# A change to a kernel

A Trainium2 kernel in raw Bass. Each change is traced through the code before it is run; then its result is given, and at the end why.

## The inputs

From the reference program:

~~~python
kernel_name = 'mk_lm_tower_d1_tok_ids2048_r4_351864'
~~~

The reference program's inputs, by name, type and shape:

~~~text
x: int32 [1, 2048]
L0_tok_emb_table: float32 [128, 512]
L0_tok_norm_weight: float32 [512]
L0_tok_proj_weight: float32 [512, 512]
L0_attn_Wq: float32 [16, 512, 32]
L0_attn_bq: float32 [16, 32]
L0_attn_Wk: float32 [16, 512, 32]
L0_attn_bk: float32 [16, 32]
L0_attn_Wv: float32 [16, 512, 32]
L0_attn_bv: float32 [16, 32]
L0_attn_Wo: float32 [512, 512]
L0_attn_bo: float32 [512]
L0_ffn_gate_w: float32 [512, 8]
L0_ffn_up_w: float32 [512, 2048]
L0_ffn_down_w: float32 [2048, 512]
L0_ffn_expert_weight: float32 [512, 512]
L0_ffn_ln_gamma: float32 [512]
L0_ffn_ln_beta: float32 [512]
~~~

## The kernel

This version passes the check below. Parts that the changes do not touch are left out, as marked.

~~~python
import concourse.bass as bass
from concourse import mybir
from contextlib import ExitStack
F32 = mybir.dt.float32
F16 = mybir.dt.float16
I32 = mybir.dt.int32
ALU = mybir.AluOpType
ACT = mybir.ActivationFunctionType
AX = mybir.AxisListType
ABSMAX = bass.bass_isa.ReduceOp.absmax
P = 128
SEQ = 2048
DM = 512
KC = DM // P
HEADS = 16
HD = DM // HEADS
INTER = 2048
IC = INTER // P
NEXP = 8
GT = 512
GROUPS = SEQ // GT
TILES = GT // P
HQ = HEADS // 4
UNITS = HQ * TILES
UBUF = 4
RING = 3
EXPERT_BANK = (0, 1, 0, 0)
# ... lines 28 to 33 stand in the diff
EPS_LN = 1e-5
def tower(nc, ids_col, emb, norm_w, proj_t, wq, wk, wv, bq, bk, bv, wo, bo, up, down, expert, gate, gamma, beta, out):
    ctx = ExitStack()
    with ctx:
        def sb(name, shape, dt):
            return ctx.enter_context(nc.sbuf_tensor(name, shape, dt))
        def sem(name):
            return ctx.enter_context(nc.semaphore(name))
        wo_hl = sb("wo_hl", [P, 2, KC, DM], F16)
        up_hl = sb("up_hl", [P, 2, KC, INTER], F16)
        ex_hl = sb("ex_hl", [P, 2, KC, DM], F16)
        dn_hl = sb("dn_hl", [P, 2, IC, DM], F16)
# ... lines 46 to 49 left out
        lnc = sb("lnc", [P, SEQ // P, P], F32)
        val = sb("val", [P, DM], F32)
        prob = sb("prob", [P, UBUF, 4, P], F32)
        probT = sb("probT", [P, 2, 4, GT], F32)
        yt_hl = sb("yt_hl", [P, 2, HQ, GT], F16)
        rawu = sb("rawu", [P, KC * INTER], F32)
        tokr = rawu[:, 0:1024].rearrange("p (b n) -> p b n", b=2)
        xrow = rawu[:, 1024:2048].rearrange("p (b n) -> p b n", b=2)
        h1 = rawu[:, 2048:4096].rearrange("p (j n) -> p j n", j=TILES)
        h1b = rawu[:, 4096:6144].rearrange("p (j n) -> p j n", j=TILES)
        xt_hl = rawu[:, 6144:8192].bitcast(F16).rearrange("p (a k t) -> p a k t", a=2, k=KC)
        rawd = sb("rawd", [P, IC * DM], F32)
# ... lines 62 to 65 left out
        sq_hl = rawd[:, 5120:5120 + RING * DM].bitcast(F16).rearrange("p (b a n) -> p b a n", b=RING, a=2)
        gam = rawd[:, 5120 + RING * DM:5120 + RING * DM + DM]
# ... lines 68 to 78 stand in the diff
        colT = pflat[:, 2 * DM:3 * DM].rearrange("p (k v) -> p k v", k=KC)
        kT = pflat[:, 3 * DM:4 * DM].rearrange("p (k v) -> p k v", k=KC)
# ... lines 81 to 87 stand in the diff
        identh = sflat[:, 3 * DM + 2 * P:3 * DM + 2 * P + P // 2].bitcast(F16)
        ident = sb("ident", [P, P], F32)
        tri = sb("tri", [P, P], F16)
        ones = sb("ones", [P, P], F16)
        lnb = sb("lnb", [P, 2], F32)
# ... lines 93 to 97 left out
        mxs = sb("mxs", [P, 4], F32)
# ... lines 99 to 103 left out
        inv = sb("inv", [P, 8], F32)
        scl = sb("scl", [P, 8], F32)
        kap = sb("kap", [P, 4], F32)
# ... lines 107 to 119 left out
        vex = sb("vex", [P, TILES], F32)
        rsx = sb("rsx", [P, TILES], F32)
# ... lines 122 to 128 left out
        SC, TK, VL, WO, EX, GA, UP, DN = range(8)
        KO, KE, KY = range(3)
        bank = [ctx.enter_context(nc.psum_tensor(f"bank{i}", [P, 512], F32)) for i in range(8)]
        psY, psU, psS, psT = bank[0:4], bank[4:6], bank[6], bank[7]
        ld = {n: sem("ld_" + n) for n in ("idc", "emb", "nw", "proj", "wq", "wk", "wv", "bqk", "bv", "bo",
                                          "wo", "up0", "up1", "up2", "up3", "gate", "ex", "dn", "gam")}
        s_iota, s_pool0, s_dve, s_act = sem("s_iota"), sem("s_pool0"), sem("s_dve"), sem("s_act")
        s_ohr, s_cnt, s_lnraw, s_unseen, s_lnc = (sem(n) for n in ("s_ohr", "s_cnt", "s_lnraw", "s_unseen", "s_lnc"))
# ... lines 137 to 143 stand in the diff
            "s_whi", "s_wlo", "s_uphi", "s_uplo", "s_dnhi", "s_dnlo"))
        s_scored, s_added, s_max, s_exp, s_rec, s_norm, s_trn, s_pt = (sem(n) for n in (
            "s_scored", "s_added", "s_max", "s_exp", "s_rec", "s_norm", "s_trn", "s_pt"))
        s_pv, s_yh, s_yl = sem("s_pv"), sem("s_yh"), sem("s_yl")
        s_tg, s_wo, s_tokr, s_h1, s_bn, s_agg, s_ve, s_rs, s_x, s_xt, s_xh, s_xl, s_h1b = (sem(n) for n in (
            "s_tg", "s_wo", "s_tokr", "s_h1", "s_bn", "s_agg", "s_ve", "s_rs", "s_x", "s_xt", "s_xh", "s_xl", "s_h1b"))
        s_gate, s_top, s_rout, s_up, s_relu, s_sq, s_sh, s_sl, s_dn, s_ex, s_moe = (sem(n) for n in (
# ... lines 151 to 154 left out
        def need(eng, s, value):
            if isinstance(value, int) and value <= 0:
                return
            eng.wait_ge(s, value)
# ... lines 159 to 162 left out
        def _(sp):
            for b in range(2):
                sp.sem_inc(s_out[b], 16)
            def load(dst, src, name):
                sp.dma_start(dst, src).then_inc(ld[name], 16)
            load(row, emb, "emb")
# ... lines 169 to 174 stand in the diff
            load(wk_sb, wk.rearrange("(k p) n -> p k n", p=P), "wk")
# ... lines 176 to 182 stand in the diff
            load(rawg[:, :, :], gate.rearrange("(k p) n -> p k n", p=P), "gate")
            load(rawd[:, :].rearrange("p (k n) -> p k n", k=IC), down.rearrange("(k p) n -> p k n", p=P), "dn")
# ... lines 185 to 196 left out
        def _(pool):
# ... lines 198 to 211 left out
            def rsqrt(dst, src, n):
                return nc.gpsimd.tensor_tensor(dst, src, half[:, 0:n], ALU.pow)
# ... lines 214 to 228 stand in the diff
            pool.wait_ge(s_ssw, 2)
            nc.gpsimd.partition_all_reduce(amw[:, :], ssw[:, :], P, ABSMAX).then_inc(s_amw, 1)
            pool.wait_ge(s_amw, 2)
# ... lines 232 to 237 stand in the diff
            nc.gpsimd.tensor_tensor(ams[:, 0:2], ams[:, 0:2], ams[:, 2:4], ALU.add).then_inc(s_ams, 1)
            pool.wait_ge(s_ams, 2)
# ... lines 240 to 254 stand in the diff
                pool.wait_ge(s_zn, g * TILES + j + 1)
                nc.gpsimd.tensor_tensor(y[:, j], y[:, j], gam, ALU.mult).then_inc(s_zg, 1)
# ... lines 257 to 263 stand in the diff
                row_plus_beta(j, 0)
            with pool.Fori(0, GROUPS - 1) as g:
# ... lines 266 to 278 left out
        def _(act):
            def copy(dst, src, scale=None):
                if scale is None:
                    return nc.scalar.copy(dst, src)
                return nc.scalar.activation(dst, src, ACT.Copy, scale=scale)
            act.wait_ge(s_rowT, 1)
# ... lines 285 to 327 stand in the diff
                act.wait_ge(ld["dn"], 16)
                nc.scalar.activation(dn_hl[:, 1, 4 * k:4 * k + 4].rearrange("p k n -> p (k n)"),
                                     rawd[:, k * 2048:(k + 1) * 2048], ACT.Square,
                                     accum_out=ssq[:, k:k + 1]).then_inc(s_ssq, 1)
            def exps(u, g):
                act.wait_ge(s_max, g * UNITS + u + 1)
                for h in range(4):
# ... lines 335 to 343 stand in the diff
                copy(probT[:, q % 2, :, j * P:(j + 1) * P],
                     ps[:, :].rearrange("p (h t) -> p h t", h=4)).then_inc(s_pt, 1)
            def evac_y(q, g):
                act.wait_ge(s_pv, g * HQ + q + 1)
                copy(yt_hl[:, 0, q], psT[:, :]).then_inc(s_yh, 1)
            def token_rows(j, g, ps=psS):
                act.wait_ge(s_tg, g * TILES + j + 1)
# ... lines 351 to 360 stand in the diff
                                     scale=2.0 ** -(XSHIFT + RSHIFT)).then_inc(s_relu, 1)
                act.wait_ge(s_relu, g * IC + i + 1)
# ... lines 363 to 368 left out
                copy(sq_hl[:, i % RING, 0], sqr[:, i % 2]).then_inc(s_sh, 1)
            def shared_norm(j, g):
                act.wait_ge(s_nb, g + 1)
# ... lines 372 to 402 stand in the diff
                    square(i, g)
# ... lines 404 to 408 left out
                evac_probs(UNITS - 1, g + 1)
# ... lines 410 to 420 stand in the diff
                square(i, GROUPS - 1)
        @block.vector
        def _(dve):
            chain = [0]
            def link(ins):
                chain[0] += 1
                ins.then_inc(s_dve, 1)
                dve.wait_ge(s_dve, chain[0])
            def largest(col, src, ax):
                return nc.vector.tensor_reduce(mx[:, col:col + 1], src, ax, ALU.max, apply_absolute_value=True)
# ... lines 431 to 434 left out
            def scales(a, b, n):
                dve.wait_ge(s_am, n)
                link(nc.vector.tensor_scalar(p2[:, a:b], am[:, a:b], 2.0 ** -100, 2.0 ** 100, ALU.max, ALU.min))
                link(nc.vector.tensor_scalar(p2[:, a:b].bitcast(I32), p2[:, a:b].bitcast(I32), 0x7F800000, None,
                                             ALU.bitwise_and))
                link(nc.vector.tensor_scalar(inv[:, a:b], p2[:, a:b], 2.0 ** -TOP, None, ALU.mult))
                link(nc.vector.tensor_scalar(scl[:, a:b].bitcast(I32), p2[:, a:b].bitcast(I32), 0x7F800000, None,
                                             ALU.bitwise_xor))
                link(nc.vector.tensor_scalar(scl[:, a:b], scl[:, a:b], 2.0 ** (TOP - 1), None, ALU.mult))
                nc.vector.tensor_scalar(p2[:, a:b], scl[:, a:b], 1.0, None, ALU.mult).then_inc(s_scl, 1)
# ... lines 445 to 455 left out
            nc.vector.tensor_scalar(stat[:, 0, 0:1], stat[:, 0, 3:4], 1.0 / DM, EPS_RMS, ALU.mult,
                                    ALU.add).then_inc(s_var0, 1)
            dve.wait_ge(ld["nw"], 16)
            dve.wait_ge(s_rs0, 1)
# ... lines 460 to 465 stand in the diff
            nc.vector.tensor_scalar(stat[:, 0, 1:2], stat[:, 0, 3:4], 1.0 / DM, EPS_RMS, ALU.mult,
                                    ALU.add).then_inc(s_var0, 1)
# ... lines 468 to 478 left out
            link(largest(TK, tok[:, :], AX.X))
# ... lines 480 to 504 stand in the diff
            nc.vector.tensor_tensor(val[:, :], psT[:, :], bv_sb, ALU.add).then_inc(s_vsum, 1)
            dve.wait_ge(s_vsum, 1)
            link(largest(VL, val[:, :], AX.X))
            dve.wait_ge(s_tab, 1)
# ... lines 509 to 532 stand in the diff
                link(nc.vector.tensor_scalar(kap[:, KY:KY + 1], kap[:, KY:KY + 1], kap[:, KY:KY + 1], inv[:, DN:DN + 1],
# ... lines 534 to 545 stand in the diff
                    prob[:, u % UBUF], ps[:, :].rearrange("p (h v) -> p h v", h=4), inv[:, SC:SC + 1],
                    lnc[:, bass.ds(tile, 1), :].broadcast_to([P, 4, P]), ALU.mult, ALU.add).then_inc(s_added, 1)
                dve.wait_ge(s_added, g * UNITS + u + 1)
                nc.vector.tensor_reduce(nmax[:, u % UBUF], prob[:, u % UBUF], AX.X, ALU.max, negate=True).then_inc(s_max, 1)
            def normalise(u, g):
                dve.wait_ge(s_exp, g * UNITS + u + 1)
                nc.vector.reciprocal(rinv[:, u % UBUF], rsum[:, u % UBUF]).then_inc(s_rec, 1)
                dve.wait_ge(s_rec, g * UNITS + u + 1)
                nc.vector.tensor_tensor(prob[:, u % UBUF], prob[:, u % UBUF],
                                        rinv[:, u % UBUF].unsqueeze(2).broadcast_to([P, 4, P]), ALU.mult).then_inc(s_norm, 1)
# ... lines 556 to 561 stand in the diff
                need(dve, s_h1b, g * TILES)
                nc.vector.scalar_tensor_tensor(h1[:, j], ps[:, :], kap[:, KO:KO + 1], tokr[:, j % 2], ALU.mult,
                                               ALU.add).then_inc(s_h1, 1)
                dve.wait_ge(s_h1, g * TILES + j + 1)
                nc.vector.bn_stats(bnx[:, j], h1[:, j]).then_inc(s_bn, 1)
                dve.wait_ge(s_bn, g * TILES + j + 1)
                carry_wait()
                nc.vector.bn_aggr(mvx[:, j], bnx[:, j]).then_inc(s_agg, 1)
                dve.wait_ge(s_agg, g * TILES + j + 1)
                nc.vector.tensor_scalar(vex[:, j:j + 1], mvx[:, j, 1:2], EPS_LN, 2.0 ** (-2 * XSHIFT), ALU.add,
                                        ALU.mult).then_inc(s_ve, 1)
            def layer_norm(j, g):
                dve.wait_ge(s_rs, g * TILES + j + 1)
                if j >= 2:
# ... lines 576 to 585 stand in the diff
                carry_wait()
# ... lines 587 to 620 left out
            def last_rows(j, g):
# ... lines 622 to 628 left out
                dve.wait_ge(s_out[j % 2], g * (8 * TILES) + (j // 2 + 1) * 16)
# ... lines 630 to 667 stand in the diff
                    if i > 0:
# ... lines 669 to 680 left out
                residual(1, g + 1)
# ... lines 682 to 698 stand in the diff
                low_square(i, GROUPS - 1)
# ... lines 700 to 704 left out
        def _(pe):
            mm = nc.tensor.matmul
            def split_product(dst, stat_hl, mov_hl, n, steps, start=True, stop=True):
                for k in range(steps):
                    for a, b in ((0, 0), (0, 1), (1, 0)):
                        last = mm(dst, stat_hl(a, k), mov_hl(b, k), start=start and k == 0 and a == b,
# ... lines 711 to 721 stand in the diff
                for k in range(KC):
# ... lines 723 to 734 left out
            for j in range(SEQ // P):
                c = slice((j % 8) * P, (j % 8 + 1) * P)
# ... lines 737 to 742 stand in the diff
            for i, w in enumerate((wq_sb, wk_sb)):
                pe.wait_ge(ld["wq" if i == 0 else "wk"], 16)
# ... lines 745 to 749 left out
            pe.wait_ge(ld["wv"], 16)
            for k in range(KC):
# ... lines 752 to 810 stand in the diff
                last.then_inc(s_tg, 1)
# ... lines 812 to 823 stand in the diff
                pe.wait_ge(s_tokr, (g + 1) * TILES)
# ... lines 825 to 845 left out
            def expert_product(j, g, ps=None):
# ... lines 847 to 853 left out
                split_product((ps or psU[EXPERT_BANK[j]])[:, :], lambda a, k: xt_hl[:, a, k, c], lambda b, k: ex_hl[:, b, k], DM,
                              KC).then_inc(s_ex, 1)
# ... lines 856 to 879 stand in the diff
                gate_logits(g)
# ... lines 881 to 897 left out
                down_tile(0, IC - 1, g).then_inc(s_dt, 1)
# ... lines 899 to 912 stand in the diff
                if i == 0:
                    pe.wait_ge(s_rout, GROUPS)
# ... lines 915 to 949 left out
~~~

## The check

Each version is built for the chip and then run in the instruction-level simulator with its race detector on. The run must end, and the outputs must be finite and agree with the reference within bounds. A version can fail by a data race, a semaphore race, a deadlock, NaN or inf, wrong values, a read of memory that it has not written, or a refusal by the build. The simulator fills memory that was never written with NaN and refuses most reads of bytes that still belong to an earlier tile. The race detector takes semaphore waits and drains, with what follows from them, as order. Queue order serves between TensorE's matmuls and transposes, except in the row-tile case below; on another engine it does not order a compute instruction's write after an earlier compute instruction's read, whatever the distance. It also counts as data races, when nothing orders them, two engines on one PSUM bank and 32-partition quadrant, reads included; two matmuls from different row tiles of one tiling mode into one bank and quadrant; and two Pool instructions in which different Q7 cores both read or both write the same 16 partitions, the cores being counted from each operand's start partition. A wait on an engine's compute instruction covers its earlier compute instructions. Most reads of SBUF or PSUM bytes last written under another tensor's name are refused, padding included.

## Change 1, to the kernel above

~~~diff
--- before.py
+++ after.py
@@ -28,6 +28,7 @@
 TOP = 14
 XSHIFT = 11
 RSHIFT = 17
+UP_SCALED, DN_SCALED = 2, 2
 TINY = 1e-18
 UNSEEN = 1e28
 EPS_RMS = 1e-6
@@ -68,11 +69,14 @@
         bet = rawd[:, 5120 + RING * DM + DM:5120 + RING * DM + 2 * DM]
         raww = yt_hl[:, :, :, :].rearrange("p a k n -> p (a k n)").bitcast(F32).rearrange("p (k n) -> p k n", k=KC)
         rawe = probT[:, 1]
+        probT0 = probT[:, 0].rearrange("p h t -> p (h t)").rearrange("p (b h t) -> p b h t", b=UBUF, h=4)
         wflat = dn_hl[:, :, :, :].rearrange("p a k n -> p (a k n)").bitcast(F32).rearrange("p (w k n) -> p w k n", w=4, k=KC)
         pj_sb, wq_sb, wk_sb, wv_sb = (wflat[:, i] for i in range(4))
         exf = ex_hl[:, :, :, :].rearrange("p a k n -> p (a k n)")
         ohr = exf[:, 0:2048].rearrange("p (j v) -> p j v", v=P)
-        unseen = exf[:, 2048:3072].bitcast(F32)
+        ohr_sum = exf[:, 2048:3072].rearrange("p (b n) -> p b n", b=2)
+        bv_sb = exf[:, 3072:4096].bitcast(F32)
+        unseen = probT[:, 0]
         pflat = prob[:, :, :, :].rearrange("p b j v -> p (b j v)")
         row = pflat[:, 0:DM]
         nrm = pflat[:, DM:2 * DM]
@@ -81,7 +85,6 @@
         tok = sb("tok", [P, DM], F32)
         sflat = sc_hl[:, :, :, :].rearrange("p a h v -> p (a h v)").bitcast(F32)
         bo_sb = sflat[:, 0:DM]
-        bv_sb = sflat[:, DM:2 * DM]
         qT = sflat[:, 2 * DM:3 * DM].rearrange("p (k v) -> p k v", k=KC)
         iota_v = sflat[:, 3 * DM:3 * DM + P]
         iota_vi = sflat[:, 3 * DM + P:3 * DM + 2 * P].bitcast(I32)
@@ -137,7 +140,7 @@
         s_var0, s_rs0, s_row, s_rowT, s_colT, s_proj, s_psb = (sem(n) for n in (
             "s_var0", "s_rs0", "s_row", "s_rowT", "s_colT", "s_proj", "s_psb"))
         s_qkv, s_qk, s_tab, s_ohT, s_oht = sem("s_qkv"), sem("s_qk"), sem("s_tab"), sem("s_ohT"), sem("s_oht")
-        s_vsum, s_ssq, s_ams, s_ssw, s_amw = (sem(n) for n in ("s_vsum", "s_ssq", "s_ams", "s_ssw", "s_amw"))
+        s_tsum, s_upsc, s_dnsc, s_vsum, s_ssq, s_ams, s_ssw, s_amw = (sem(n) for n in ("s_tsum", "s_upsc", "s_dnsc", "s_vsum", "s_ssq", "s_ams", "s_ssw", "s_amw"))
         s_mx, s_am, s_scl = sem("s_mx"), sem("s_am"), sem("s_scl")
         s_hi, s_lo, s_val = sem("s_hi"), sem("s_lo"), sem("s_val")
         s_whi, s_wlo, s_uphi, s_uplo, s_dnhi, s_dnlo = (sem(n) for n in (
@@ -169,6 +172,8 @@
             load(idc[:, :].bitcast(I32), ids_col, "idc")
             load(nrm, norm_w.partition_broadcast(P), "nw")
             load(pj_sb, proj_t.rearrange("(k p) n -> p k n", p=P), "proj")
+            for k in range(2):
+                load(rawu[:, k * INTER:(k + 1) * INTER], up[k * P:(k + 1) * P, :], f"up{k}")
             load(wq_sb, wq.rearrange("(k p) n -> p k n", p=P), "wq")
             load(bqk[:, 0], bq, "bqk")
             load(bqk[:, 1], bk, "bqk")
@@ -176,7 +181,7 @@
             load(wv_sb, wv.rearrange("(k p) n -> p k n", p=P), "wv")
             load(bv_sb, bv.partition_broadcast(P), "bv")
             load(bo_sb, bo.partition_broadcast(P), "bo")
-            for k in range(KC):
+            for k in range(2, KC):
                 load(rawu[:, k * INTER:(k + 1) * INTER], up[k * P:(k + 1) * P, :], f"up{k}")
             load(raww, wo.rearrange("(k p) n -> p k n", p=P), "wo")
             load(rawe, expert.rearrange("(k p) n -> p k n", p=P), "ex")
@@ -214,15 +219,26 @@
             def all_largest(dst, src, n):
                 pool.wait_ge(s_mx, n)
                 nc.gpsimd.partition_all_reduce(dst, src, P, ABSMAX).then_inc(s_am, 1)
-            for i in range(3):
+            def token_norm(i):
                 pool.wait_ge(s_var0, i + 1)
                 rsqrt(stat[:, 1, i:i + 1], stat[:, 0, i:i + 1], 1).then_inc(s_rs0, 1)
+            token_norm(0)
+            pool.wait_ge(s_ohr, 1)
+            tiles = [ohr[:, 4 * b:4 * b + 4, :].rearrange("p j v -> p (j v)") for b in range(3)]
+            nc.gpsimd.tensor_tensor(ohr_sum[:, 0], tiles[0], tiles[1], ALU.add).then_inc(s_tsum, 1)
+            pool.wait_ge(s_tsum, 1)
+            nc.gpsimd.tensor_tensor(ohr_sum[:, 1], ohr_sum[:, 0], tiles[2], ALU.add).then_inc(s_tsum, 1)
+            token_norm(1)
+            token_norm(2)
             all_largest(am[:, UP:UP + 1], mx[:, UP:UP + 1], 1)
             all_largest(am[:, SC:VL + 1], mx[:, SC:VL + 1], 2)
             def up_low(k):
+                raw = rawu[:, k * INTER:(k + 1) * INTER]
                 pool.wait_ge(s_uphi, k + 1)
-                nc.gpsimd.tensor_tensor(up_hl[:, 1, k], rawu[:, k * INTER:(k + 1) * INTER], up_hl[:, 0, k],
-                                        ALU.subtract).then_inc(s_uplo, 1)
+                if k >= UP_SCALED:
+                    nc.gpsimd.tensor_tensor(raw, raw, scl[:, UP:UP + 1].broadcast_to([P, INTER]), ALU.mult).then_inc(s_upsc, 1)
+                    pool.wait_ge(s_upsc, k - UP_SCALED + 1)
+                nc.gpsimd.tensor_tensor(up_hl[:, 1, k], raw, up_hl[:, 0, k], ALU.subtract).then_inc(s_uplo, 1)
             up_low(0)
             pool.wait_ge(s_mx, 3)
             nc.gpsimd.partition_all_reduce(am[:, GA:GA + 1], mx[:, GA:GA + 1], P, ABSMAX).then_inc(s_amw, 1)
@@ -232,6 +248,10 @@
             nc.gpsimd.tensor_tensor(am[:, WO:EX + 1], amw[:, :], root[:, 0:2], ALU.pow).then_inc(s_am, 1)
             for k in range(1, KC):
                 up_low(k)
+            def row_norm(j, g):
+                pool.wait_ge(s_ve, g * TILES + j + 1)
+                rsqrt(rsx[:, j:j + 1], vex[:, j:j + 1], 1).then_inc(s_rs, 1)
+            row_norm(0, 0)
             pool.wait_ge(s_ssq, 4)
             nc.gpsimd.partition_all_reduce(ams[:, :], ssq[:, :], P, ABSMAX).then_inc(s_ams, 1)
             pool.wait_ge(s_ams, 1)
@@ -240,15 +260,24 @@
             nc.gpsimd.tensor_tensor(ams[:, 0:1], ams[:, 0:1], ams[:, 1:2], ALU.add).then_inc(s_ams, 1)
             pool.wait_ge(s_ams, 3)
             nc.gpsimd.tensor_tensor(am[:, DN:DN + 1], ams[:, 0:1], root[:, 0:1], ALU.pow).then_inc(s_am, 1)
-            for k in range(4):
+            def down_low(k):
+                raw = rawd[:, k * 2048:(k + 1) * 2048]
                 pool.wait_ge(s_dnhi, k + 1)
-                nc.gpsimd.tensor_tensor(dn_hl[:, 1, 4 * k:4 * k + 4],
-                                        rawd[:, k * 2048:(k + 1) * 2048].rearrange("p (k n) -> p k n", k=4),
+                if k >= DN_SCALED:
+                    nc.gpsimd.tensor_tensor(raw, raw, scl[:, DN:DN + 1].broadcast_to([P, INTER]), ALU.mult).then_inc(s_dnsc, 1)
+                    pool.wait_ge(s_dnsc, k - DN_SCALED + 1)
+                nc.gpsimd.tensor_tensor(dn_hl[:, 1, 4 * k:4 * k + 4], raw.rearrange("p (k n) -> p k n", k=4),
                                         dn_hl[:, 0, 4 * k:4 * k + 4], ALU.subtract).then_inc(s_dnlo, 1)
+            down_low(0)
+            row_norm(1, 0)
+            down_low(1)
+            row_norm(2, 0)
+            down_low(2)
+            down_low(3)
+            row_norm(3, 0)
             def row_norms(g):
                 for j in range(TILES):
-                    pool.wait_ge(s_ve, g * TILES + j + 1)
-                    rsqrt(rsx[:, j:j + 1], vex[:, j:j + 1], 1).then_inc(s_rs, 1)
+                    row_norm(j, g)
             def row_plus_beta(j, g):
                 nc.gpsimd.tensor_tensor(h1b[:, j], h1[:, j], bet, ALU.add).then_inc(s_h1b, 1)
             def finish(j, g):
@@ -257,7 +286,6 @@
                 pool.wait_ge(s_zg, g * TILES + j + 1)
                 pool.wait_ge(s_out[j % 2], g * (8 * TILES) + (j // 2 + 1) * 16)
                 nc.gpsimd.tensor_tensor(fin[:, j % 2], y[:, j], h1b[:, j], ALU.add).then_inc(s_fin, 1)
-            row_norms(0)
             pool.wait_ge(ld["gam"], 32)
             pool.wait_ge(s_h1, TILES)
             for j in range(TILES):
@@ -285,43 +313,52 @@
             copy(colT, psS[:, :]).then_inc(s_colT, 1)
             act.wait_ge(s_proj, 1)
             copy(tok[:, :], psT[:, :]).then_inc(s_psb, 1)
-            def ln_counts(b, src):
-                dst = lnc[:, 4 * b:4 * b + 4, :].rearrange("p j v -> p (j v)")
+            def ln_counts(b):
                 act.wait_ge(s_cnt, b + 1)
-                nc.scalar.activation(dst, src[:, :], ACT.Ln, bias=lnb[:, 0:1]).then_inc(s_lnraw, 1)
+                nc.scalar.activation(lnc[:, 4 * b:4 * b + 4, :].rearrange("p j v -> p (j v)"), bank[b][:, :], ACT.Ln,
+                                     bias=lnb[:, 0:1]).then_inc(s_lnraw, 1)
+            def push_down(b):
                 act.wait_ge(s_lnraw, b + 1)
-                need(act, s_lnc, b)
-                nc.scalar.activation(unseen, dst, ACT.Relu, bias=lnb[:, 1:2], scale=-UNSEEN).then_inc(s_unseen, 1)
-            ln_counts(0, bank[0])
-            ln_counts(1, bank[1])
+                nc.scalar.activation(unseen[:, b], lnc[:, 4 * b:4 * b + 4, :].rearrange("p j v -> p (j v)"), ACT.Relu,
+                                     bias=lnb[:, 1:2], scale=-UNSEEN).then_inc(s_unseen, 1)
+            ln_counts(0)
+            ln_counts(1)
             for b in range(2):
                 act.wait_ge(s_ohT, b + 1)
                 copy(oht[:, b * 1024:(b + 1) * 1024], psU[b][:, :].bitcast(F16)).then_inc(s_oht, 1)
+            push_down(0)
             act.wait_ge(s_rowT, 2)
             copy(colT, psS[:, :]).then_inc(s_colT, 1)
-            for n, (w, l) in enumerate(((raww, "wo"), (rawe, "ex"))):
+            for b in range(2, GROUPS):
+                ln_counts(b)
+            for b in range(1, GROUPS):
+                push_down(b)
+            def row_squares(n, w, l):
                 act.wait_ge(ld[l], 16)
                 nc.scalar.activation(up_hl[:, 1, n], w.rearrange("p k n -> p (k n)"), ACT.Square,
                                      accum_out=ssw[:, n:n + 1]).then_inc(s_ssw, 1)
             def up_high(k):
                 act.wait_ge(s_scl, 1)
+                last = copy(up_hl[:, 0, k], rawu[:, k * INTER:(k + 1) * INTER], scl[:, UP:UP + 1])
+                if k >= UP_SCALED:
+                    last.then_inc(s_uphi, 1)
+            def up_scaled(k):
                 raw = rawu[:, k * INTER:(k + 1) * INTER]
-                copy(up_hl[:, 0, k], raw, scl[:, UP:UP + 1])
                 copy(raw, raw, scl[:, UP:UP + 1]).then_inc(s_uphi, 1)
-            for k in range(3):
-                up_high(k)
+            row_squares(0, raww, "wo")
+            up_high(0)
+            up_scaled(0)
             act.wait_ge(s_scl, 2)
             for j in range(4):
                 copy(sc_hl[:, 0].rearrange("p (c j) v -> p c j v", j=4)[:, :, j, :],
                      bank[j][:, :].rearrange("p (c v) -> p c v", v=P), scl[:, SC:SC + 1]).then_inc(s_hi, 1)
             copy(tk_hl[:, 0], tok[:, :], scl[:, TK:TK + 1]).then_inc(s_hi, 1)
-            ln_counts(2, psS)
-            ln_counts(3, psT)
+            row_squares(1, rawe, "ex")
             def output_high():
                 act.wait_ge(s_scl, 3)
                 copy(wo_hl[:, 0], raww, scl[:, WO:WO + 1]).then_inc(s_whi, 1)
             def expert_high():
-                act.wait_ge(s_lnc, 4)
+                act.wait_ge(s_vsum, 1)
                 copy(ex_hl[:, 0], rawe, scl[:, EX:EX + 1]).then_inc(s_whi, 1)
                 copy(gt_hl[:, 0], rawg[:, :, :], scl[:, GA:GA + 1]).then_inc(s_whi, 1)
             def down_squares(k):
@@ -335,9 +372,16 @@
                     last = nc.scalar.activation(prob[:, u % UBUF, h, :], prob[:, u % UBUF, h, :], ACT.Exp,
                                                 bias=nmax[:, u % UBUF, h:h + 1], accum_out=rsum[:, u % UBUF, h:h + 1])
                 last.then_inc(s_exp, 1)
-            def evac_probs(u, g, bank_of=None):
+            def evac_probs_alone(u):
+                act.wait_ge(s_trn, u + 1)
+                copy(probT0[:, u % UBUF], psU[u % 2][:, :].rearrange("p (h t) -> p h t", h=4)).then_inc(s_pt, 1)
+            def evac_y_alone(j):
+                act.wait_ge(s_pv, j + 1)
+                act.wait_ge(s_wlo, 1)
+                copy(yt_hl[:, 0, :, j * P:(j + 1) * P], (psT, psY[3])[j % 2][:, :].rearrange("p (q t) -> p q t", q=HQ)).then_inc(s_yh, 1)
+            def evac_probs(u, g):
                 q, j = u // TILES, u % TILES
-                ps = psT if bank_of is None else bank_of
+                ps = psT
                 act.wait_ge(s_trn, g * UNITS + u + 1)
                 if q >= 2 and j == 0:
                     act.wait_ge(s_pv, g * HQ + q - 1)
@@ -351,10 +395,10 @@
                 if j >= 2:
                     act.wait_ge(s_h1, g * TILES + j - 1)
                 copy(tokr[:, j % 2], ps[:, :], inv[:, TK:TK + 1]).then_inc(s_tokr, 1)
-            def split_x(j, g, b):
+            def split_x(j, g, ps):
                 act.wait_ge(s_xt, g * TILES + j + 1)
                 copy(xt_hl[:, 0, :, j * P:(j + 1) * P],
-                     psU[b][:, :].rearrange("p (k t) -> p k t", k=KC)).then_inc(s_xh, 1)
+                     ps[:, :].rearrange("p (k t) -> p k t", k=KC)).then_inc(s_xh, 1)
             def square(i, g):
                 act.wait_ge(s_up, g * IC + i + 1)
                 nc.scalar.activation(relu[:, i % 2], psU[i % 2][:, :], ACT.Relu,
@@ -372,31 +416,36 @@
                 nc.scalar.activation(y[:, j], y[:, j], ACT.Identity, scale=rsy[:, j:j + 1],
                                      bias=nbias[:, j:j + 1]).then_inc(s_zn, 1)
             exps(0, 0)
-            up_high(3)
             exps(1, 0)
             for u in range(UNITS):
                 if u < UNITS - 2:
                     exps(u + 2, 0)
-                if u == 4:
-                    act.wait_ge(s_wlo, 3)
-                if u % TILES == 0 and u > 0:
-                    evac_y(u // TILES - 1, 0)
-                evac_probs(u, 0, psU[u % 2])
+                evac_probs_alone(u)
+                j, step = u // HQ - 1, u % HQ
+                if step == 0 and j >= 1:
+                    act.wait_ge(s_uplo, KC)
+                    split_x(j - 1, 0, psS)
+                if step == 0 and j >= 0:
+                    evac_y_alone(j)
+                if step == 2 and j >= 0:
+                    act.wait_ge(s_uplo, 1)
+                    token_rows(j, 0)
                 if u == 0:
+                    up_high(1)
+                if u == 1:
                     output_high()
-                if u == 1:
+                if u == 2:
+                    up_scaled(1)
+                if u in (3, 4):
+                    up_high(u - 1)
+                if u == 5:
                     expert_high()
-                if u in (5, 6, 7, 8):
-                    down_squares(u - 5)
-            evac_y(HQ - 1, 0)
-            act.wait_ge(s_uplo, KC)
-            for j in range(3):
-                token_rows(j, 0, psY[j % 2])
-            split_x(0, 0, 1)
-            token_rows(3, 0, psY[1])
-            split_x(1, 0, 1)
-            split_x(2, 0, 1)
-            split_x(3, 0, 0)
+                if u in (6, 7, 8, 9):
+                    down_squares(u - 6)
+            evac_y_alone(TILES - 1)
+            split_x(TILES - 2, 0, psS)
+            token_rows(TILES - 1, 0)
+            split_x(TILES - 1, 0, psU[0])
             act.wait_ge(s_dnlo, 4)
             with act.Fori(0, GROUPS - 1) as g:
                 for i in range(IC):
@@ -410,11 +459,11 @@
                 evac_y(HQ - 1, g + 1)
                 for j in range(3):
                     token_rows(j, g + 1)
-                split_x(0, g + 1, 1)
+                split_x(0, g + 1, psU[1])
                 token_rows(3, g + 1)
-                split_x(1, g + 1, 1)
-                split_x(2, g + 1, 1)
-                split_x(3, g + 1, 0)
+                split_x(1, g + 1, psU[1])
+                split_x(2, g + 1, psU[1])
+                split_x(3, g + 1, psU[0])
                 for j in range(TILES):
                     shared_norm(j, g)
             for i in range(IC):
@@ -460,6 +509,12 @@
             nc.vector.scalar_tensor_tensor(row, row, stat[:, 1, 0:1], nrm, ALU.mult, ALU.mult).then_inc(s_row, 1)
             nc.vector.tensor_tensor(ohr, iota_v.unsqueeze(1).broadcast_to([P, SEQ // P, P]),
                                     tmpc2[:, :].unsqueeze(2).broadcast_to([P, SEQ // P, P]), ALU.is_equal).then_inc(s_ohr, 1)
+            def up_largest(k):
+                dve.wait_ge(ld[f"up{k}"], 16)
+                link(nc.vector.tensor_reduce(mxs[:, k:k + 1], rawu[:, k * INTER:(k + 1) * INTER], AX.X, ALU.max,
+                                             apply_absolute_value=True))
+            up_largest(0)
+            up_largest(1)
             dve.wait_ge(s_psb, 1)
             link(nc.vector.tensor_tensor_reduce(out=nrm, in0=tok[:, :], in1=tok[:, :], scale=1.0, scalar=0.0,
                                                 op0=ALU.mult, op1=ALU.add, accum_out=stat[:, 0, 3:4]))
@@ -480,25 +535,24 @@
             def counts_done(b):
                 lb = lnc[:, 4 * b:4 * b + 4, :].rearrange("p j v -> p (j v)")
                 dve.wait_ge(s_unseen, b + 1)
-                nc.vector.tensor_tensor(lb, lb, unseen, ALU.subtract).then_inc(s_lnc, 1)
+                nc.vector.tensor_tensor(lb, lb, unseen[:, b], ALU.subtract).then_inc(s_lnc, 1)
             counts_done(0)
-            counts_done(1)
-            for k in range(KC):
-                dve.wait_ge(ld[f"up{k}"], 16)
-                link(nc.vector.tensor_reduce(mxs[:, k:k + 1], rawu[:, k * INTER:(k + 1) * INTER], AX.X, ALU.max,
-                                             apply_absolute_value=True))
-            largest(UP, mxs[:, :], AX.X).then_inc(s_mx, 1)
-            dve.wait_ge(s_mx, 1)
             dve.wait_ge(ld["bqk"], 32)
             dve.wait_ge(s_qkv, 1)
             for m in range(KC):
                 last = nc.vector.tensor_scalar(qT[:, m], psU[0][:, m * P:(m + 1) * P], bqk[:, 0, m:m + 1], float(HD) ** -0.5,
                                                ALU.add, ALU.mult)
             last.then_inc(s_qk, 1)
+            up_largest(2)
             dve.wait_ge(s_qkv, 2)
             for m in range(KC):
                 last = nc.vector.tensor_scalar(kT[:, m], psU[1][:, m * P:(m + 1) * P], bqk[:, 1, m:m + 1], None, ALU.add)
             last.then_inc(s_qk, 1)
+            up_largest(3)
+            largest(UP, mxs[:, :], AX.X).then_inc(s_mx, 1)
+            dve.wait_ge(s_mx, 1)
+            for b in range(1, GROUPS):
+                counts_done(b)
             scales(UP, UP + 1, 1)
             dve.wait_ge(s_qkv, 3)
             dve.wait_ge(ld["bv"], 16)
@@ -509,24 +563,24 @@
             for j in range(4):
                 link(nc.vector.tensor_reduce(mxs[:, j:j + 1], bank[j][:, :], AX.X, ALU.max, apply_absolute_value=True))
             largest(SC, mxs[:, :], AX.X).then_inc(s_mx, 1)
+            scales(SC, VL + 1, 2)
             dve.wait_ge(ld["gate"], 16)
             largest(GA, rawg[:, :, :], AX.XY).then_inc(s_mx, 1)
-            scales(SC, VL + 1, 2)
             nc.vector.tensor_scalar(val[:, :], val[:, :], scl[:, VL:VL + 1], None, ALU.mult).then_inc(s_val, 1)
             for j in range(4):
                 low(sc_hl[:, 1].rearrange("p (c j) v -> p c j v", j=4)[:, :, j, :],
                     bank[j][:, :].rearrange("p (c v) -> p c v", v=P),
                     sc_hl[:, 0].rearrange("p (c j) v -> p c j v", j=4)[:, :, j, :], SC, s_hi, s_lo, j + 1)
             low(tk_hl[:, 1], tok[:, :], tk_hl[:, 0], TK, s_hi, s_lo, 5)
-            counts_done(2)
-            counts_done(3)
             def output_low():
                 low(wo_hl[:, 1], raww, wo_hl[:, 0], WO, s_whi, s_wlo, 1)
             def expert_low():
                 low(ex_hl[:, 1], rawe, ex_hl[:, 0], EX, s_whi, s_wlo, 2)
                 low(gt_hl[:, 1], rawg[:, :, :], gt_hl[:, 0], GA, s_whi, s_wlo, 3)
-            def undo_factors():
-                link(nc.vector.tensor_scalar(kap[:, KO:KO + 1], inv[:, VL:VL + 1], inv[:, WO:WO + 1], None, ALU.mult))
+            def undo_factors(which):
+                if which == KO:
+                    link(nc.vector.tensor_scalar(kap[:, KO:KO + 1], inv[:, VL:VL + 1], inv[:, WO:WO + 1], None, ALU.mult))
+                    return
                 link(nc.vector.tensor_scalar(kap[:, KE:KE + 1], inv[:, GA:GA + 1], inv[:, EX:EX + 1],
                                              2.0 ** (-2 * XSHIFT), ALU.mult, ALU.mult))
                 link(nc.vector.tensor_scalar(kap[:, KY:KY + 1], inv[:, UP:UP + 1], 2.0 ** RSHIFT, None, ALU.mult))
@@ -534,12 +588,15 @@
                                              ALU.mult, ALU.mult))
             def down_high(k):
                 raw = rawd[:, k * 2048:(k + 1) * 2048].rearrange("p (k n) -> p k n", k=4)
-                nc.vector.tensor_scalar(dn_hl[:, 0, 4 * k:4 * k + 4], raw, scl[:, DN:DN + 1], None, ALU.mult)
-                nc.vector.tensor_scalar(raw, raw, scl[:, DN:DN + 1], None, ALU.mult).then_inc(s_dnhi, 1)
+                last = nc.vector.tensor_scalar(dn_hl[:, 0, 4 * k:4 * k + 4], raw, scl[:, DN:DN + 1], None, ALU.mult)
+                if k < DN_SCALED:
+                    last = nc.vector.tensor_scalar(raw, raw, scl[:, DN:DN + 1], None, ALU.mult)
+                last.then_inc(s_dnhi, 1)
             def carry_wait():
                 nc.vector.tensor_copy(carrier[:, :], half[:, 0:1])
-            def bias_and_max(u, g, ps=psS):
-                tile = g * TILES + u % TILES
+            def bias_and_max(u, g, ps=psS, tile=None):
+                if tile is None:
+                    tile = g * TILES + u % TILES
                 dve.wait_ge(s_scored, g * UNITS + u + 1)
                 need(dve, s_trn, g * UNITS + u + 1 - UBUF)
                 nc.vector.scalar_tensor_tensor(
@@ -556,6 +613,11 @@
             def low_y(q, g):
                 dve.wait_ge(s_yh, g * HQ + q + 1)
                 nc.vector.tensor_tensor(yt_hl[:, 1, q], psT[:, :], yt_hl[:, 0, q], ALU.subtract).then_inc(s_yl, 1)
+            def low_y_alone(j):
+                dve.wait_ge(s_yh, j + 1)
+                t = slice(j * P, (j + 1) * P)
+                nc.vector.tensor_tensor(yt_hl[:, 1, :, t], (psT, psY[3])[j % 2][:, :].rearrange("p (q t) -> p q t", q=HQ),
+                                        yt_hl[:, 0, :, t], ALU.subtract).then_inc(s_yl, 1)
             def residual(j, g, ps=psT):
                 dve.wait_ge(s_wo, g * TILES + j + 1)
                 dve.wait_ge(s_tokr, g * TILES + j + 1)
@@ -576,10 +638,10 @@
                     dve.wait_ge(s_xt, g * TILES + j - 1)
                 nc.vector.tensor_scalar(xrow[:, j % 2], h1[:, j], mvx[:, j, 0:1], rsx[:, j:j + 1], ALU.subtract,
                                         ALU.mult).then_inc(s_x, 1)
-            def low_x(j, g, b):
+            def low_x(j, g, ps):
                 dve.wait_ge(s_xh, g * TILES + j + 1)
                 c = slice(j * P, (j + 1) * P)
-                nc.vector.tensor_tensor(xt_hl[:, 1, :, c], psU[b][:, :].rearrange("p (k t) -> p k t", k=KC),
+                nc.vector.tensor_tensor(xt_hl[:, 1, :, c], ps[:, :].rearrange("p (k t) -> p k t", k=KC),
                                         xt_hl[:, 0, :, c], ALU.subtract).then_inc(s_xl, 1)
             def routing(g):
                 dve.wait_ge(s_gate, g + 1)
@@ -630,38 +692,39 @@
                 nc.vector.scalar_tensor_tensor(fin[:, j % 2], y[:, j], rsy[:, j:j + 1], h1b[:, j], ALU.mult,
                                                ALU.add).then_inc(s_fin, 1)
             for u in range(3):
-                bias_and_max(u, 0, psY[u])
+                bias_and_max(u, 0, psY[u % 2], u // HQ)
             for u in range(UNITS):
                 normalise(u, 0)
                 if u < UNITS - 3:
-                    bias_and_max(u + 3, 0, psY[(u + 3) % 4])
-                if u % TILES == 0 and u > 0:
-                    low_y(u // TILES - 1, 0)
+                    bias_and_max(u + 3, 0, psY[(u + 3) % 2], (u + 3) // HQ)
+                j, step = u // HQ - 1, u % HQ
+                if step == 0 and j >= 1:
+                    low_x(j - 1, 0, psS)
+                if step == 1 and j >= 0:
+                    low_y_alone(j)
                 if u == 0:
                     scales(WO, GA + 1, 3)
+                if u == 1:
+                    undo_factors(KO)
                 if u == 2:
                     output_low()
-                if u == 3:
+                if u == 6:
                     expert_low()
-                if u == 11:
+                if step == 2 and j >= 0:
+                    dve.wait_ge(s_uplo, 2)
+                    residual(j, 0, psY[2])
+                if step == 3 and j >= 0:
+                    layer_norm(j, 0)
+                if u == 10:
                     scales(DN, DN + 1, 4)
-                if u in (11, 12, 13, 14):
-                    down_high(u - 11)
-            low_y(HQ - 1, 0)
-            undo_factors()
-            dve.wait_ge(s_uplo, KC)
-            residual(0, 0, psY[2])
-            residual(1, 0, psY[3])
-            layer_norm(0, 0)
-            residual(2, 0, psY[2])
-            low_x(0, 0, 1)
-            layer_norm(1, 0)
-            residual(3, 0, psY[3])
-            low_x(1, 0, 1)
-            layer_norm(2, 0)
-            layer_norm(3, 0)
-            low_x(2, 0, 1)
-            low_x(3, 0, 0)
+                if u in (10, 11, 12, 13):
+                    down_high(u - 10)
+            low_y_alone(TILES - 1)
+            low_x(TILES - 2, 0, psS)
+            residual(TILES - 1, 0, psY[2])
+            undo_factors(KE)
+            layer_norm(TILES - 1, 0)
+            low_x(TILES - 1, 0, psU[0])
             with dve.Fori(0, GROUPS - 1) as g:
                 routing(g)
                 for i in range(IC):
@@ -682,17 +745,17 @@
                 layer_norm(0, g + 1)
                 shared_rows(1, g)
                 residual(2, g + 1)
-                low_x(0, g + 1, 1)
+                low_x(0, g + 1, psU[1])
                 layer_norm(1, g + 1)
                 shared_rows(2, g)
                 residual(3, g + 1)
-                low_x(1, g + 1, 1)
+                low_x(1, g + 1, psU[1])
                 layer_norm(2, g + 1)
                 layer_norm(3, g + 1)
                 expert_rows(3, g)
-                low_x(2, g + 1, 1)
+                low_x(2, g + 1, psU[1])
                 shared_rows(3, g)
-                low_x(3, g + 1, 0)
+                low_x(3, g + 1, psU[0])
                 shared_norm(g)
             routing(GROUPS - 1)
             for i in range(IC):
@@ -711,11 +774,14 @@
                                   stop=stop and k == steps - 1 and a == 1)
                 return last
             def counts(b, dst):
-                for j in range(4 * b, 4 * b + 4):
-                    c = slice((j % 4) * P, (j % 4 + 1) * P)
-                    for i in range(j):
-                        mm(dst[:, c], ones[:, :], ohr[:, i, :], start=i == 0, stop=False)
-                    last = mm(dst[:, c], tri[:, :], ohr[:, j, :], start=j == 0, stop=True)
+                before = [ohr[:, i, :] for i in range(4)] if b == 1 else [] if b == 0 else [
+                    ohr_sum[:, b - 2, i * P:(i + 1) * P] for i in range(4)]
+                for j in range(4):
+                    c = slice(j * P, (j + 1) * P)
+                    earlier = before + [ohr[:, 4 * b + i, :] for i in range(j)]
+                    for n, rows in enumerate(earlier):
+                        mm(dst[:, c], ones[:, :], rows, start=n == 0, stop=False)
+                    last = mm(dst[:, c], tri[:, :], ohr[:, 4 * b + j, :], start=not earlier, stop=True)
                 last.then_inc(s_cnt, 1)
             def token_columns(n):
                 pe.wait_ge(s_row, n + 1)
@@ -737,6 +803,9 @@
                 last = nc.tensor.transpose(psU[j // 8][:, :].bitcast(F16)[:, c], ohr[:, j, :], identh)
                 if j % 8 == 7:
                     last.then_inc(s_ohT, 1)
+            for b in range(2, GROUPS):
+                pe.wait_ge(s_tsum, b - 1)
+                counts(b, bank[b])
             token_columns(1)
             pe.wait_ge(s_colT, 2)
             pe.wait_ge(s_oht, 2)
@@ -752,59 +821,62 @@
                 last = mm(psT[:, :], colT[:, k], wv_sb[:, k], start=k == 0, stop=k == KC - 1)
             last.then_inc(s_qkv, 1)
             pe.wait_ge(s_qk, 2)
-            pe.wait_ge(s_unseen, 2)
+            pe.wait_ge(s_lnraw, GROUPS)
             for c in range(KC):
                 for j in range(4):
                     r = slice(HD * j, HD * (j + 1))
                     last = mm(bank[j][:, c * P:(c + 1) * P], qT[r, c, :], kT[r, c, :], start=True, stop=True)
             last.then_inc(s_tab, 1)
-            counts(2, psS)
-            pe.wait_ge(s_vsum, 1)
-            counts(3, psT)
-            def score(u, g, ps=psS, banks=1):
-                q, j = u // TILES, u % TILES
-                need(pe, s_added, g * UNITS + u + 1 - banks)
-                if u == 0:
-                    need(pe, s_tokr, g * TILES)
-                t = bass.ds(g * GT + j * P, P)
+            def table_rows(ps, t, q):
                 for a in range(2):
                     last = mm(ps[:, :], oht[:, t], sc_hl[:, a, 4 * q:4 * q + 4, :].rearrange("p h v -> p (h v)"),
                               start=a == 0, stop=a == 1)
                 last.then_inc(s_scored, 1)
-            def transpose_probs(u, g, alone=False):
-                ps = psU[u % 2] if alone else psT
-                pe.wait_ge(s_norm, g * UNITS + u + 1)
-                if alone:
-                    need(pe, s_pt, u - 1)
-                else:
-                    need(pe, s_pt, g * UNITS + u)
-                    if u % TILES == 0 and u > 0:
-                        pe.wait_ge(s_yl, g * HQ + u // TILES)
-                    if u == 0:
-                        need(pe, s_h1, g * TILES)
+            def score(u, g):
+                q, j = u // TILES, u % TILES
+                need(pe, s_added, g * UNITS + u)
+                if u == 0:
+                    need(pe, s_tokr, g * TILES)
+                table_rows(psS, bass.ds(g * GT + j * P, P), q)
+            def score_alone(u):
+                j, q = u // HQ, u % HQ
+                need(pe, s_added, u - 1)
+                table_rows(psY[u % 2], slice(j * P, (j + 1) * P), q)
+            def probs_transposed(ps, u):
                 for h in range(4):
                     last = nc.tensor.transpose(ps[:, h * P:(h + 1) * P], prob[:, u % UBUF, h, :], ident[:, :])
                 last.then_inc(s_trn, 1)
-            def attend(q, g, alone=False):
+            def transpose_probs(u, g):
+                pe.wait_ge(s_norm, g * UNITS + u + 1)
+                need(pe, s_pt, g * UNITS + u)
+                if u % TILES == 0 and u > 0:
+                    pe.wait_ge(s_yl, g * HQ + u // TILES)
+                if u == 0:
+                    need(pe, s_h1, g * TILES)
+                probs_transposed(psT, u)
+            def transpose_probs_alone(u):
+                pe.wait_ge(s_norm, u + 1)
+                need(pe, s_pt, u - 1)
+                probs_transposed(psU[u % 2], u)
+            def attend(q, g):
                 pe.wait_ge(s_pt, g * UNITS + (q + 1) * TILES)
-                if alone:
-                    need(pe, s_yl, q)
                 for h in range(4):
                     c = (4 * q + h) * HD
                     last = mm(psT[HD * h:HD * (h + 1), :], val[:, c:c + HD], probT[:, q % 2, h, :],
                               start=True, stop=True)
                 last.then_inc(s_pv, 1)
-            def attention_out(j, g, alone=False):
-                psK, psO = (psY[j % 2], psY[2 + j % 2]) if alone else (psS, psT)
-                if alone:
-                    pe.wait_ge(s_yl, HQ)
-                    need(pe, s_h1, j - 1)
-                elif j == 0:
-                    pe.wait_ge(s_yl, (g + 1) * HQ)
-                    pe.wait_ge(s_added, (g + 1) * UNITS)
-                else:
-                    pe.wait_ge(s_tokr, g * TILES + j)
-                    pe.wait_ge(s_h1, g * TILES + j)
+            def attend_alone(u):
+                j, q = u // HQ, u % HQ
+                pe.wait_ge(s_pt, u + 1)
+                if q == 0:
+                    need(pe, s_yl, j - 1)
+                for h in range(4):
+                    c = (4 * q + h) * HD
+                    last = mm((psT, psY[3])[j % 2][HD * h:HD * (h + 1), q * P:(q + 1) * P], val[:, c:c + HD],
+                              probT0[:, u % UBUF, h, :], start=True, stop=True)
+                if q == HQ - 1:
+                    last.then_inc(s_pv, 1)
+            def output_rows(j, g, psK, psO):
                 t = bass.ds(g * GT + j * P, P)
                 for a in range(2):
                     last = mm(psK[:, :], oht[:, t], tk_hl[:, a], start=a == 0, stop=a == 1)
@@ -812,12 +884,24 @@
                 c = slice(j * P, (j + 1) * P)
                 split_product(psO[:, :], lambda a, k: yt_hl[:, a, k, c], lambda b, k: wo_hl[:, b, k], DM,
                               KC).then_inc(s_wo, 1)
-            def transpose_rows(j, g, b, bank_free):
+            def attention_out(j, g):
+                if j == 0:
+                    pe.wait_ge(s_yl, (g + 1) * HQ)
+                    pe.wait_ge(s_added, (g + 1) * UNITS)
+                else:
+                    pe.wait_ge(s_tokr, g * TILES + j)
+                    pe.wait_ge(s_h1, g * TILES + j)
+                output_rows(j, g, psS, psT)
+            def attention_out_alone(j):
+                pe.wait_ge(s_yl, j + 1)
+                need(pe, s_xl, j)
+                need(pe, s_h1, j)
+                output_rows(j, 0, psS, psY[2])
+            def transpose_rows(j, g, ps, bank_free):
                 pe.wait_ge(s_x, g * TILES + j + 1)
-                if bank_free is not None:
-                    need(pe, *bank_free)
+                pe.wait_ge(*bank_free)
                 for k in range(KC):
-                    last = nc.tensor.transpose(psU[b][:, k * P:(k + 1) * P], xrow[:, j % 2, k * P:(k + 1) * P],
+                    last = nc.tensor.transpose(ps[:, k * P:(k + 1) * P], xrow[:, j % 2, k * P:(k + 1) * P],
                                                ident[:, :])
                 last.then_inc(s_xt, 1)
             def gate_logits(g):
@@ -856,24 +940,24 @@
             pe.wait_ge(s_lo, 5)
             pe.wait_ge(s_val, 1)
             for u in range(3):
-                score(u, 0, psY[u], 4)
+                score_alone(u)
             for u in range(UNITS):
                 if u < UNITS - 3:
-                    score(u + 3, 0, psY[(u + 3) % 4], 4)
-                if u == 2:
-                    pe.wait_ge(s_unseen, 4)
-                transpose_probs(u, 0, True)
-                if u % TILES == 0 and u > 0:
-                    attend(u // TILES - 1, 0, True)
-            attend(HQ - 1, 0, True)
+                    score_alone(u + 3)
+                transpose_probs_alone(u)
+                if u > 0:
+                    attend_alone(u - 1)
+                j, step = u // HQ - 1, u % HQ
+                if step == 1 and j >= 0:
+                    if j == 0:
+                        pe.wait_ge(s_wlo, 1)
+                    attention_out_alone(j)
+                if step == 3 and j >= 0:
+                    transpose_rows(j, 0, psS, (s_tokr, j + 1))
+            attend_alone(UNITS - 1)
+            attention_out_alone(TILES - 1)
+            transpose_rows(TILES - 1, 0, psU[0], (s_pt, UNITS))
             pe.wait_ge(s_wlo, 3)
-            for j in range(3):
-                attention_out(j, 0, True)
-            transpose_rows(0, 0, 1, None)
-            attention_out(3, 0, True)
-            transpose_rows(1, 0, 1, (s_xl, 1))
-            transpose_rows(2, 0, 1, (s_xl, 2))
-            transpose_rows(3, 0, 0, None)
             pe.wait_ge(s_uplo, KC)
             pe.wait_ge(s_dnlo, 4)
             with pe.Fori(0, GROUPS - 1) as g:
@@ -899,14 +983,14 @@
                 attention_out(1, g + 1)
                 down_tile(1, IC - 1, g).then_inc(s_dt, 1)
                 attention_out(2, g + 1)
-                transpose_rows(0, g + 1, 1, (s_moe, g * TILES + 2))
+                transpose_rows(0, g + 1, psU[1], (s_moe, g * TILES + 2))
                 down_tile(2, IC - 1, g).then_inc(s_dt, 1)
                 attention_out(3, g + 1)
-                transpose_rows(1, g + 1, 1, (s_xl, g * TILES + TILES + 1))
+                transpose_rows(1, g + 1, psU[1], (s_xl, g * TILES + TILES + 1))
                 expert_product(3, g)
-                transpose_rows(2, g + 1, 1, (s_xl, g * TILES + TILES + 2))
+                transpose_rows(2, g + 1, psU[1], (s_xl, g * TILES + TILES + 2))
                 down_tile(3, IC - 1, g).then_inc(s_dt, 1)
-                transpose_rows(3, g + 1, 0, (s_moe, g * TILES + 4))
+                transpose_rows(3, g + 1, psU[0], (s_moe, g * TILES + 4))
             gate_logits(GROUPS - 1)
             for i in range(IC):
                 up_chunk(i, GROUPS - 1)
~~~

### Trace

1. Diff, in order.
 - Constants `UP_SCALED, DN_SCALED = 2, 2`.
 - `probT0` and `unseen` are views of `probT[:, 0]`; `ohr_sum` is `exf[2048:3072]`; `bv_sb` moves from `sflat` to `exf[3072:4096]`.
 - New semaphores `s_tsum`, `s_upsc`, `s_dnsc`.
 - SP loads `up0`, `up1` earlier.
 - Pool: one-hot sums, in-place scaling of `rawu`/`rawd` for k>=2, `row_norm` calls interleaved with `down_low`.
 - ACT: `ln_counts` and `push_down` split, all counts now in `bank[b]`; group 0 goes tile by tile.
 - DVE: `up_largest` moved, `low_y_alone`, `undo_factors` split, group 0 interleaved.
 - PE: `counts` uses sums; `score_alone`, `attend_alone`, `attention_out_alone`, and `transpose_rows` with a bank argument.

2. Aliases. `ex_hl` holds 2*4*512 = 4096 F16: `ohr` 0:2048, `ohr_sum` 2048:3072, `bv_sb` 1024 F16 = 512 F32. They are disjoint. Does `expert_high` overwrite `ohr` too early? It writes `ex_hl[:, 0]` at u=5. ACT has passed `act.wait_ge(s_cnt, b + 1)` for b=3, and PE issues that count after the one-hot transposes and after `s_tsum` 2, so PE and Pool reads are covered. `expert_low` writes the second half after `s_whi` 2, which inherits this; the `bv_sb` read is covered by `dve.wait_ge(s_vsum, 1)`. Ordered.

3. Counts. For b=2, `ohr_sum[:, 0]` is tiles 0-3 plus 4-7, so four `ones` products cover eight tiles; b=3 adds 8-11. The values are at most 3, exact in F16. For b=0, j=0, `earlier` is empty and the `tri` matmul has start=True. Each column group finishes before the next starts, so clearing the bank's bits harms nothing: the Trainium skill's page on PSUM says that `first_mm` clears bits, not data. Tables overwrite banks 0-3 only after `pe.wait_ge(s_lnraw, GROUPS)`.

4. Can the prologue block? Pool needs only `s_ohr` for the sums; PE's counts 2 and 3 then proceed, then `token_columns(1)`. DVE gets `s_row` 2 through `token_norm(1)` and `token_norm(2)`, which follow the sums. `counts_done(0)` needs `push_down(0)`, after the `s_ohT` copies. DVE's later `counts_done(1..3)` need `ln_counts(3)`, which has no DVE dependency left. `scales(SC..., 2)` needs `s_mx` 2, and the gate maximum gives 3 afterwards, which Pool awaits only after `up_low(0)`. No cycle. DVE reads `lnc` in `bias_and_max` after several `link` waits, which cover the earlier subtracts.

5. `unseen` against `probT0`: the first `evac_probs_alone` waits `s_trn` 1, from `s_norm` 1, a DVE instruction later than every `counts_done`. `rawe` is `probT[:, 1]`, untouched by the alone path. Slot u%4 is rewritten after `s_trn` u+1; PE issues transpose u after `attend_alone(u - 2)`, so the reader u-4 is done.

6. Raw weights. `s_uphi` gets 1 from `up_scaled(0)`, 2 from `up_scaled(1)` at u=2, 3 and 4 from `up_high(2)`, `up_high(3)` at u=3, 4. Pool's in-place product for k=2 waits for `s_uphi` 3, then `s_upsc` 1 before the subtract. Question: `up_scaled(1)` writes `raw` after `up_high(1)` read it on ACT; does anything order them? The waits between (`s_max` 4 and 5, `s_trn` 2 and 3) need `s_exp` no later than 3 and `s_pt` no later than 1, all issued before `up_high(1)`. So no semaphore does. The retained pair for k=0, and the pair in `down_high`, have the same shape: an in-place instruction that itself rereads the same bytes on the same engine. The passing version held the very same two copies with no wait for k=1, so distance adds no new hazard. This remains the least comfortable place.

7. Down weights: k=2, 3 are scaled by Pool after `s_dnhi` 3, 4; ACT's `rawd` reads are covered by `pool.wait_ge(s_ssq, 4)`. `scales(DN, DN + 1, 4)`: `s_am` gets UP 1, SC 2, WO 3, DN 4. Agrees.

8. Reuse of `rawu`. tokr and xrow lie in k=0, h1 in k=1, h1b in k=2, xt_hl in k=3. `token_rows(0, 0)` waits `s_uplo` 1, `residual` waits 2, the first `split_x` waits KC=4. Pool's write of h1b after its own k=2 reads: Pool waits `s_h1` 4, and DVE has by then waited `s_rs` 1, which Pool raised after `up_low(3)`. Closed.

9. PSUM in group 0. Scores use `psY[0..1]`, with `s_added` u-1 covering unit u-2. Transposes use `psU[u % 2]`, with `s_pt` u-1. `attend_alone` alternates `psT` and `psY[3]`: unit 8 (j=2, `psT`) waits `s_yl` 1, so ACT's and DVE's reads for j=0 are over. `psS` carries token rows, then x transposes: `transpose_rows` waits `s_tokr` j+1, and the next `attention_out_alone` waits `s_xl` j. `psY[2]` waits `s_h1` j. For the last tile, `psU[0]` waits `s_pt` 16. Every bank has one user at a time.

10. Units 4 to 9 by hand. ACT u=4: `evac_y_alone(0)` needs `s_pv` 1 (PE u=4, attend 3) and `s_wlo` 1 (DVE u=2), which protects `raww`. DVE u=5: `low_y_alone(0)`. PE u=5: `attention_out_alone(0)`. ACT u=6: `token_rows(0)`. DVE u=6: `expert_low` (ACT u=5), then `residual(0)`. Pool: `row_norm(0, 0)` after `up_low(3)` (ACT u=4). DVE u=7: `layer_norm(0)`; PE u=7: `transpose_rows(0)`; ACT u=8: `split_x(0)`; DVE u=8: `low_x(0)`; PE u=9: second output with `s_xl` 1. At DVE u=8, `bias_and_max(11)` needs score 11, issued at the start of PE u=8, and `s_trn` 8, from PE u=7. No engine waits on a later step of its own.

11. Units 10 to 15 and the tail. DVE u=10: `residual(1)`, then DN scales (squares finished at ACT u=9, Pool past `row_norm(0, 0)`), `down_high(0)`. Pool: `down_low(0)`, `row_norm(1, 0)`; DVE u=11 `layer_norm(1)` gets `s_rs` 2 before `down_high(1)`. `row_norm(2, 0)` needs `s_dnhi` 2 (u=11) and `s_ve` 3 (u=14), ahead of u=15. Tail: ACT `split_x(2)` precedes `token_rows(3)`, and PE's last output waits `s_xl` 3. No cycle.

12. Values and totals: tile u//HQ and head group u%HQ agree in `score_alone`, `bias_and_max` and `attend_alone`. TILES = HQ = 4, so `s_pv`, `s_yh`, `s_yl` end at 4, matching the loop's offsets. The `kap` KO factor is set at u=1, before its first use at u=6; KE and KY follow the DN scales.

13. No race, cycle or wrong value follows from the printed lines. The riskiest new access is the reuse of `psS` between token rows and x transposes, closed by `need(pe, s_xl, j)` and `(s_tokr, j + 1)`; the remaining doubt is step 6. The forecast is a pass.

Verdict before the run: it passes the check (chance of passing: 77 in 100).

### Result

The version passed the check.

## Why change 1 passed

A near version deadlocked:

~~~text
DeadlockException: Deadlock detected!
simulate(): machine quiescent with 21 timeline(s) still parked — deadlock:
  core 0 I-1255: parked on SemWait { wait: SyncWait { sync_type: semaphore, id: 178, ant_name: Some("s_rs"), wait_mode: sem_ge_imm, wait_value: Some(1), wait_reg: None }, receive_overhead_ns: 7 }
  core 0 I-178: parked on SemWait { wait: SyncWait { sync_type: semaphore, id: 144, ant_name: Some("s_ssq"), wait_mode: sem_ge_imm, wait_value: Some(4), wait_reg: None }, receive_overhead_ns: 35 }
[cut]
~~~

From that version to this one:

~~~diff
--- before.py
+++ after.py
@@ -249,4 +249,8 @@
             for k in range(1, KC):
                 up_low(k)
+            def row_norm(j, g):
+                pool.wait_ge(s_ve, g * TILES + j + 1)
+                rsqrt(rsx[:, j:j + 1], vex[:, j:j + 1], 1).then_inc(s_rs, 1)
+            row_norm(0, 0)
             pool.wait_ge(s_ssq, 4)
             nc.gpsimd.partition_all_reduce(ams[:, :], ssq[:, :], P, ABSMAX).then_inc(s_ams, 1)
@@ -265,8 +269,4 @@
                 nc.gpsimd.tensor_tensor(dn_hl[:, 1, 4 * k:4 * k + 4], raw.rearrange("p (k n) -> p k n", k=4),
                                         dn_hl[:, 0, 4 * k:4 * k + 4], ALU.subtract).then_inc(s_dnlo, 1)
-            def row_norm(j, g):
-                pool.wait_ge(s_ve, g * TILES + j + 1)
-                rsqrt(rsx[:, j:j + 1], vex[:, j:j + 1], 1).then_inc(s_rs, 1)
-            row_norm(0, 0)
             down_low(0)
             row_norm(1, 0)
~~~

The riskiest place is where Pool raises `s_rs` relative to its wait on `s_ssq`. In tile 0, DVE's `layer_norm(0, 0)` at u=7 needs `s_rs` 1, while the four `down_squares` stand at ACT u=6 to 9.

The near version places `row_norm(0, 0)` after `pool.wait_ge(s_ssq, 4)`. DVE then parks at u=7, so `normalise(8)` never issues. PE parks at u=7 in `transpose_rows(0, 0)`, which waits for `s_x` 1 from that `layer_norm`, so unit 8 is never transposed, and ACT stops at u=8 in `evac_probs_alone(8)`, before `down_squares(2)`. `s_ssq` stays at 2. The message shows both ends: one instruction parked on `s_rs` >= 1, another on `s_ssq` >= 4. The count of 2 and the links between come from the code, not from the cut message.

In this version `row_norm(0, 0)` stands directly after the `up_low` loop. It needs `s_ve` 1 from `residual(0, 0)` at DVE u=6, which needs `s_uplo` 2 and token rows, but no `s_ssq`. `up_low(3)` needs `s_uphi` 4, given at ACT u=4. So `s_rs` 1 arrives, DVE passes u=7 and the squares finish. The deciding rule comes from the code: Pool's program order must not put a wait for ACT's later work ahead of a signal which that work needs.

The trace in hindsight. The forecast was right. Steps 10 and 11 decided it: they place `row_norm(0, 0)` after `up_low(3)` and note "squares finished at ACT u=9, Pool past `row_norm(0, 0)`". They do not spell out what the reverse order would do, and step 13 named the reuse of `psS` as riskiest, where the near version broke on the Pool order.

Step 6 rested partly on the passing code for `up_high(1)` and `up_scaled(1)`. Its counts are right: `s_max` 4 and 5, `s_trn` 2 and 3. Its list of waits leaves out `act.wait_ge(s_scl, 3)` of `output_high()` at u=1, which does not depend on `up_high(1)` either, so its conclusion stands. The run shows that the race detector did not flag the pair; it shows neither why nor anything about the chip.

To carry over. When work is interleaved across engines, check that no engine's queue places a wait on another engine's later steps ahead of the signal those steps depend on. Run the unit numbers by hand through every engine in the ring.
